# A change to a kernel

A Trainium2 kernel in raw Bass for eight cores. Each change is traced through the code before it is run; then its result is given, and at the end why.

## The inputs

The reference program's inputs, by name, type and shape, before any split over the cores:

~~~text
L0_attn_hidden_states: float32 [8, 512, 128]
L0_attn_Wq: float32 [128, 128]
L0_attn_bq: float32 [128]
L0_attn_Wk: float32 [128, 128]
L0_attn_bk: float32 [128]
L0_attn_Wv: float32 [128, 128]
L0_attn_bv: float32 [128]
L0_attn_Wo: float32 [128, 128]
L0_attn_bo: float32 [128]
L0_attn_dist_emb: float32 [73, 8]
L0_ffn_Win: float32 [128, 64]
L0_ffn_bin_: float32 [64]
L0_ffn_W1: float32 [64, 16]
L0_ffn_b1: float32 [64, 16]
L0_ffn_W2: float32 [64, 16]
L0_ffn_b2: float32 [64]
L0_ffn_Wout: float32 [64, 128]
L0_ffn_bout: float32 [128]
~~~

## The kernel

This version passes the check below. Lines that stand in the diff are not repeated here, as marked.

~~~python
from contextlib import ExitStack
import numpy as np
import concourse.bass as bass
from concourse import mybir
from concourse.bass_utils import run_bass_kernel_spmd
F32 = mybir.dt.float32
F16 = mybir.dt.float16
ALU = mybir.AluOpType
ACT = mybir.ActivationFunctionType
AX_X = mybir.AxisListType.X
NCORES = 8
L, H = 512, 128
NH, D = 16, 8
LEFT, RIGHT = 64, 8
NPOS = LEFT + RIGHT + 1
M, INNER = 64, 16
P = 128
LT = L // P
LN_EPS = 1e-5
SCALE = float(D) ** -0.5
VW = 16
GQ = 16
NPAIR = L // GQ
HG = NH // 2
CH = 64
NCH = L // CH
GC = CH // GQ
BQ = 32
NEXP = NCH * LT
# ... lines 30 to 37 stand in the diff
KW = KL + L
KT0 = RTILE - RBEG
TW = KW - KT0
TL = L - RTILE
YOFF = P + LEFT - J
YL = YOFF + P
YROFF = -J
# ... lines 45 to 58 stand in the diff
AHEAD = 8
ROW, SUMS, TURN, OUT = range(4)
def events():
    ev = [(GC * c + GC - 1 if c in (0, NCH - 1) else GC * c + GC, ROW, c) for c in range(NCH)]
    for lt in range(LT):
        done = AHEAD + 2 * LT * lt + 2 * LT + 1
        ev += [(done + 1, SUMS, lt), (done + 2, TURN, lt), (done + 3, OUT, lt)]
    return sorted(ev)
EVENTS = events()
NSTEP = EVENTS[-1][0] + 1
def ring_slots():
    pair, event, n = {}, {}, 0
    for k in range(NSTEP):
        if k < NPAIR:
            pair[k] = n
            n += 2
        for step, what, i in EVENTS:
            if step == k:
                event[what, i] = n
                n += 1
    return pair, event
PAIR_SLOT, EVENT_SLOT = ring_slots()
def in_band(rt, first, n):
    lt = first // P
    if rt == lt:
        return True
    if rt < lt:
# ... lines 86 to 94 stand in the diff
        def pb(name, shape):
            return ctx.enter_context(nc.psum_tensor(name, shape, F32))
        def sem(name):
            return ctx.enter_context(nc.semaphore(name))
        base = sb("base", [P, LT, H])
        ew = sb("ew", [P, E_END])
# ... lines 101 to 107 stand in the diff
        std = sb("std", [P, LT])
        tmp = sb("tmp", [P, 3, LT])
        rstd = sb("rstd", [P, LT])
# ... lines 111 to 118 stand in the diff
        kl = sb("kl", [P, TW], F16)
        bqc = sb("bqc", [P, NH, NBLK], F16)
# ... lines 121 to 129 stand in the diff
        rden = sb("rden", [P, NH])
        onorm = sb("onorm", [P, NH, D])
        oT = sb("oT", [P, P])
        mcol = sb("mcol", [P, NCH, 2, GC])
        mrow = sb("mrow", [2 * GC, 2, P], F16)
        rows = sb("rows", [P, H])
        s_in = sb("s_in", [P, L // 2])
        relu = sb("relu", [P, INNER, L // 2])
        gT = sb("gT", [P, L // 2])
        ps_a = pb("ps_a", [P, NA, L])
        ps_b = pb("ps_b", [P, 4, L])
        ps_o = pb("ps_o", [P, L])
        ident = ew[:, E_ID:E_ID + P]
# ... lines 143 to 154 stand in the diff
        a_full, a_free, b_full, e_done = sem("a_full"), sem("a_free"), sem("b_full"), sem("e_done")
        p_done, o_free, s_rec = sem("p_done"), sem("o_free"), sem("s_rec")
        r_full, g_mul, g_add, d_out = sem("r_full"), sem("g_mul"), sem("g_add"), sem("d_out")
# ... lines 158 to 195 stand in the diff
                    sp.wait_ge(a_free, EVENT_SLOT[OUT, n] + 1)
                    sp.dma_start(out[n * P:(n + 1) * P], base[:, n]).then_inc(d_out, 16)
# ... lines 198 to 240 stand in the diff
                    nc.gpsimd.tensor_tensor(relu[:, n - 8:n], relu[:, n - 8:n], w2[:, n - 8:n], ALU.mult).then_inc(g_mul, 1)
                pool.wait_ge(g_mul, 2)
                for i in range(NADD):
                    n = INNER >> i + 1
                    if i:
                        pool.wait_ge(g_add, i)
                    nc.gpsimd.tensor_tensor(relu[:, 0:n], relu[:, 0:n], relu[:, n:2 * n], ALU.add).then_inc(g_add, 1)
                pool.wait_ge(g_add, NADD)
                nc.gpsimd.tensor_scalar(gT[:], relu[:, 0], 1.0, col(COL_B2), ALU.mult, ALU.add).then_inc(g_add, 1)
                pool.wait_ge(c_xn, LT)
                pool.wait_ge(c_rows, 1)
                nc.gpsimd.tensor_tensor(base[:], base[:], rows[:].unsqueeze(1).broadcast_to([P, LT, H]), ALU.add).then_inc(c_base, 1)
            @block.tensor
            def _(pe):
                def max_pair(p):
                    n = PAIR_SLOT[p]
# ... lines 257 to 263 stand in the diff
                        if k1 > k0:
                            for s, bank in order:
                                rows64 = slice(64 * s, 64 * s + 64)
                                w = bd[rows64].rearrange("p b h j u -> p (b h j) u")[:, :, p]
                                nc.tensor.matmul(ps_a[:, bank, k0:k1], w, kh[rows64, off + k0:off + k1], start=(k0 == 0), stop=True,
                                                 skip_group_check=True, tile_position=(64 * s, 0))
                    for s, bank in order[::-1]:
                        for b in range(GQ // J):
# ... lines 272 to 280 stand in the diff
                    lt = c * CH // P
                    k0 = RTILE * (rt - 1) if rt > lt else TL + P * rt
                    y0 = YL + P * rt + YROFF if rt > lt else P * rt + YOFF
                    if i >= 2:
# ... lines 285 to 302 stand in the diff
                        pe.wait_ge(o_free, lt)
                    pe.wait_ge(e_done, LT * (2 * lt + 1) + rt + 1)
                    for h in range(NH):
                        m = nc.tensor.matmul(ps_o[32 * (h % 4):32 * (h % 4) + VW, h // 4 * P:(h // 4 + 1) * P], vrow[:, rt, h],
                                             prob[:, lt % 2, rt, :, h], start=(rt == 0 and h < 4), stop=(rt == LT - 1),
                                             skip_group_check=True, tile_position=(0, 32 * (h % 4)))
                    m.then_inc(p_done, 1)
                def event(what, i):
                    n = EVENT_SLOT[what, i]
                    ps = ps_a[:, n % NA]
                    if n >= NA:
                        pe.wait_ge(a_free, n + 1 - NA)
                    if what == ROW:
                        pe.wait_ge(a_free, PAIR_SLOT[GC * i + GC - 1] + 2)
                        m = nc.tensor.transpose(ps[0:2 * GC, 0:P], mcol[:, i].rearrange("p s g -> p (s g)"), ident)
                    if what == SUMS:
                        pe.wait_ge(o_free, i + 1)
                        for qd in range(4):
                            m = nc.tensor.transpose(ps[:, qd * P:(qd + 1) * P], osb[:, qd * P:(qd + 1) * P], ident)
                    if what == TURN:
                        pe.wait_ge(a_free, EVENT_SLOT[SUMS, i] + 1)
                        m = nc.tensor.transpose(ps[:, 0:P], onorm[:].rearrange("p h d -> p (h d)"), ident)
                    if what == OUT:
                        pe.wait_ge(a_free, EVENT_SLOT[TURN, i] + 1)
                        pe.wait_ge(g_add, NADD + 1)
                        nc.tensor.matmul(ps[:, 0:P], oT[:], lw[:, L_WO:L_WO + H], start=True, stop=False)
                        o = L_WOUT + i // 2 * H
                        m = nc.tensor.matmul(ps[:, 0:P], gT[:, i % 2 * P:(i % 2 + 1) * P], lw[:, o:o + H], start=False, stop=True)
                    m.then_inc(a_full, 1)
                pe.wait_ge(d_early, 16)
                for n in range(LT):
                    pe.wait_ge(c_xn, n + 1)
                    nc.tensor.transpose(ps_b[:, n, 0:P], xn[:, n], ident).then_inc(t_full, 1)
                pe.wait_ge(c_xTa, 2)
# ... lines 337 to 376 stand in the diff
                        values(i // (2 * LT), i % (2 * LT))
                    for step, what, i in EVENTS:
                        if step == k and what != ROW:
                            event(what, i)
            @block.vector
            def _(dve):
                def event(what, i):
                    n = EVENT_SLOT[what, i]
                    ps = ps_a[:, n % NA]
                    dve.wait_ge(a_full, n + 1)
                    if what == ROW:
                        if i >= 2:
                            dve.wait_ge(d_m[i % 2], 16 * GC * (i // 2))
                        nc.vector.tensor_copy(mrow[:, i % 2].rearrange("u (h b j) -> u h b j", h=HG, j=J),
                                              ps[0:2 * GC, 0:P].rearrange("u (b h j) -> u h b j", h=HG, j=J)).then_inc(a_free, 1)
                    if what == SUMS:
                        sums = ps.rearrange("p (h i) -> p h i", h=NH)
                        nc.vector.reciprocal(rden[:], sums[:, :, D]).then_inc(s_rec, 1)
# ... lines 395 to 409 stand in the diff
                for n in range(LT):
                    m = nc.vector.bn_stats(stats[:, n], base[:, n])
                m.then_inc(c_stats, 1)
                dve.wait_ge(c_stats, 1)
                for n in range(LT):
                    m = nc.vector.bn_aggr(mv[:, n], stats[:, n])
                m.then_inc(c_stats, 1)
                dve.wait_ge(c_stats, 2)
                nc.vector.tensor_scalar(var[:], mv[:, :, 1], LN_EPS, None, ALU.add).then_inc(c_var, 1)
                dve.wait_ge(c_var, 2)
                nc.vector.reciprocal(tmp[:, 0], std[:]).then_inc(c_rstd, 1)
                dve.wait_ge(c_rstd, 1)
                nc.vector.scalar_tensor_tensor(out=tmp[:, 1], in0=tmp[:, 0], scalar=-0.5, in1=tmp[:, 0], op0=ALU.mult, op1=ALU.mult).then_inc(c_rstd, 1)
                dve.wait_ge(c_rstd, 2)
                nc.vector.tensor_tensor(tmp[:, 2], tmp[:, 1], var[:], ALU.mult).then_inc(c_rstd, 1)
                dve.wait_ge(c_rstd, 3)
                nc.vector.scalar_tensor_tensor(out=rstd[:], in0=tmp[:, 2], scalar=1.5, in1=tmp[:, 0], op0=ALU.add, op1=ALU.mult).then_inc(c_rstd, 1)
                dve.wait_ge(c_rstd, 4)
                for n in range(LT):
                    nc.vector.tensor_scalar(xn[:, n], base[:, n], mv[:, n, 0:1], rstd[:, n:n + 1], ALU.subtract, ALU.mult).then_inc(c_xn, 1)
                for n in (1, 3):
# ... lines 431 to 461 stand in the diff
                        for i, s in enumerate((1, 0)):
                            dve.wait_ge(a_full, n + i + 1)
                            nc.vector.tensor_reduce(mcol[:, k // GC, s, k % GC:k % GC + 1], ps_a[:, (n + i) % NA], AX_X, ALU.max,
                                                    negate=True).then_inc(a_free, 1)
                    for step, what, i in EVENTS:
                        if step == k:
                            event(what, i)
            @block.scalar
            def _(act):
                act.dma_start(ew[:], early).then_inc(d_early, 16)
                act.wait_ge(d_early, 16)
                nc.scalar.activation(warm[:, 0:1], ew[:, E_ID:E_ID + 1], ACT.Sqrt)
                act.wait_ge(c_var, 1)
                nc.scalar.activation(std[:], var[:], ACT.Sqrt).then_inc(c_var, 1)
# ... lines 476 to 504 stand in the diff
                act.wait_ge(d_late, 16)
                for k in range(INNER):
                    nc.scalar.activation(relu[:, k], s_in[:], ACT.Relu, bias=lw[:, L_B1 + k:L_B1 + k + 1],
                                         scale=lw[:, L_W1 + k:L_W1 + k + 1]).then_inc(r_full, 1)
                def take_sums(lt):
                    act.wait_ge(p_done, LT * (lt + 1))
                    if lt:
                        act.wait_ge(a_free, EVENT_SLOT[SUMS, lt - 1] + 1)
                    nc.scalar.copy(osb[:], ps_o[:]).then_inc(o_free, 1)
                for i in range(NEXP):
                    c, rt = i // LT, i % LT
                    lt = c * CH // P
                    act.wait_ge(b_full, i + 1)
# ... lines 518 to 525 stand in the diff
def lay_out(a):
    def f(name):
# ... lines 528 to 548 stand in the diff
    shapes = (("x", [L, H]), ("early", [P, E_END]), ("late", [P, L_END]), ("toep_raw", [P, YLEN]))
    ins = [nc.dram_tensor(n, s, F32, kind="ExternalInput").ap() for n, s in shapes]
    build(nc, *ins, nc.dram_tensor("out", [L, H], F32, kind="ExternalOutput").ap())
    return nc
def kernel(**inputs):
    hidden = np.asarray(inputs["L0_attn_hidden_states"])
    weights = lay_out(inputs)
    per_core = [{"x": np.ascontiguousarray(hidden[c]), **weights} for c in range(NCORES)]
    r = run_bass_kernel_spmd(build_program(), per_core, core_ids=list(range(NCORES)))
    return np.stack([r.results[c]["out"] for c in range(NCORES)])
~~~

## The check

Each version is built for the chip and then run in the instruction-level simulator with its race detector on. The run must end, and the outputs must be finite and agree with the reference within bounds. A version can fail by a data race, a semaphore race, a deadlock, NaN or inf, wrong values, a read of memory that it has not written, or a refusal by the build. The simulator fills memory that was never written with NaN and refuses most reads of bytes that still belong to an earlier tile.

## Change 1, to the kernel above

~~~diff
--- before.py
+++ after.py
@@ -30,8 +30,8 @@
 J = 4
 NBLK = L // J
 CB = CH // J
-ROWS = 3 * J * D
-U0 = 2 * J * D
+PARTS = 4
+MROW = 3 * 2 * D
 RBEG = GQ + RIGHT
 RTILE = P
 KR, KL = 0, L - RBEG
@@ -45,14 +45,15 @@
 YR = P + J
 YLEN = YL + YR
 E_WQ, E_WK, E_ID, E_COL = 0, H, 2 * H, 3 * H
-COL_BQ, COL_BK, COL_EL, COL_ER, COL_BIN, COL_B2 = range(6)
-NCOL = 6
+COL_BQ, COL_BK, COL_EL, COL_ER, COL_BIN, COL_B2, COL_BV = range(7)
+NCOL = 7
 E_M4 = E_COL + NCOL
 E_M8 = E_M4 + J
-E_END = E_M8 + HG
+E_TL, E_TR, E_LO, E_NLO = (E_M8 + HG + n for n in range(4))
+E_END = E_M8 + HG + 4
 L_WV, L_WO, L_WIN, L_WOUT = 0, H, 2 * H, 2 * H + M
 L_ROW = L_WOUT + 2 * H
-L_W1 = L_ROW + 3 * H
+L_W1 = L_ROW + 2 * H
 L_B1, L_W2 = L_W1 + INNER, L_W1 + 2 * INNER
 L_END = L_W1 + 3 * INNER
 NA = 3
@@ -86,9 +87,8 @@
         return rt * P + P - 1 > first - LEFT
     return rt * P < first + n - 1 + RIGHT
 def build(nc, x, early, late, toep_raw, out):
-    qj_d = [nc.dram_tensor(f"q_blocks_{n}", [J, D, NH, NBLK], F16, kind="Internal").ap() for n in ("hi", "lo")]
-    qn_d = [nc.dram_tensor(f"q_heads_{n}", [4, 4, D, L], F16, kind="Internal").ap() for n in ("hi", "lo")]
-    k_d = [nc.dram_tensor(f"keys_{n}", [4, 32, TW], F16, kind="Internal").ap() for n in ("hi", "lo")]
+    q_d = [nc.dram_tensor(f"q_heads_{n}", [2, 4, 2, D, L], F16, kind="Internal").ap() for n in ("hi", "lo")]
+    k_d = [nc.dram_tensor(f"keys_{n}", [2, 4, 2 * D, TW], F16, kind="Internal").ap() for n in ("hi", "lo")]
     with ExitStack() as ctx:
         def sb(name, shape, dt=F32):
             return ctx.enter_context(nc.sbuf_tensor(name, shape, dt))
@@ -101,7 +101,8 @@
         lw = sb("lw", [P, L_END])
         traw = sb("traw", [P, YLEN])
         toep = sb("toep", [P, YLEN], F16)
-        colc = sb("colc", [P, 3])
+        tlow = sb("tlow", [P, YLEN], F16)
+        colc = sb("colc", [P, 5])
         stats = sb("stats", [P, LT, 6])
         mv = sb("mv", [P, LT, 2])
         var = sb("var", [P, LT])
@@ -111,8 +112,6 @@
         warm = sb("warm", [P, 2])
         xn = sb("xn", [P, LT, H])
         xT = sb("xT", [P, L])
-        qjh = sb("qjh", [P, J, NBLK], F16)
-        qjl = sb("qjl", [P, J, NBLK], F16)
         qnh = sb("qnh", [P, L], F16)
         qnl = sb("qnl", [P, L], F16)
         kh = sb("kh", [P, KW], F16)
@@ -121,9 +120,11 @@
         bq3 = sb("bq3", [P, NBLK, NH, J], F16)
         m4h = sb("m4h", [P, J], F16)
         qbh = sb("qbh", [P, GQ // J, J, NPAIR], F16)
+        qbl = sb("qbl", [P, GQ // J, J, NPAIR], F16)
+        sel = sb("sel", [P, 2, NH, PARTS, D], F16)
         bd = sb("bd", [P, GQ // J, HG, J, NPAIR], F16)
         kst = sb("kst", [P, 4, TW], F16)
-        qbd = sb("qbd", [P, 4, 4, L], F16)
+        qbd = sb("qbd", [P, 4, 2, L], F16)
         vrow = sb("vrow", [P, LT, NH, VW])
         prob = sb("prob", [P, 2, LT, P // BQ, NH, BQ])
         osb = sb("osb", [P, L])
@@ -143,12 +144,13 @@
         def col(n):
             return ew[:, E_COL + n:E_COL + n + 1]
         d_x, d_early, d_late, d_toep = sem("d_x"), sem("d_early"), sem("d_late"), sem("d_toep")
-        d_bqc, d_kst, d_qbd = [sem(f"d_bqc{a}") for a in range(3)], sem("d_kst"), sem("d_qbd")
-        d_qj, d_qn, d_k = ([sem(f"{n}_{x}") for x in ("hi", "lo")] for n in ("d_qj", "d_qn", "d_k"))
+        d_kst, d_qbd = sem("d_kst"), sem("d_qbd")
+        d_q, d_k = ([sem(f"{n}_{x}") for x in ("hi", "lo")] for n in ("d_q", "d_k"))
         c_stats, c_var, c_rstd, c_col, c_xn = sem("c_stats"), sem("c_var"), sem("c_rstd"), sem("c_col"), sem("c_xn")
         t_full, c_xTa, c_xTd = sem("t_full"), sem("c_xTa"), sem("c_xTd")
-        q_full, k_full, v_full, s_full = sem("q_full"), sem("k_full"), sem("v_full"), sem("s_full")
-        c_qh, c_ql, c_kh, c_kl, c_toep, c_toepl = (sem(n) for n in ("c_qh", "c_ql", "c_kh", "c_kl", "c_toep", "c_toepl"))
+        q_full, k_full, v_full, s_full, b_sel = sem("q_full"), sem("k_full"), sem("v_full"), sem("s_full"), sem("b_sel")
+        c_qn, c_qnl, c_qbl, c_kh, c_kl, c_toep, c_toepl = (sem(n) for n in ("c_qn", "c_qnl", "c_qbl", "c_kh", "c_kl", "c_toep", "c_toepl"))
+        c_sel, c_bqc = sem("c_sel"), sem("c_bqc")
         c_v, c_s, c_base, c_rows, c_m4 = sem("c_v"), sem("c_s"), sem("c_base"), sem("c_rows"), sem("c_m4")
         c_qb, c_bd, c_qbd0, c_kst0, c_po = sem("c_qb"), sem("c_bd"), sem("c_qbd0"), sem("c_kst0"), sem("c_po")
         c_bq0, c_bqp = sem("c_bq0"), sem("c_bqp")
@@ -158,38 +160,35 @@
         d_m = [sem("d_m0"), sem("d_m1")]
         NQDMA = 12
         NADD = INNER.bit_length() - 1
-        def store_blocks(eng, x, src):
-            for j in range(J):
-                eng.dma_start(qj_d[x][j].rearrange("d h b -> h d b"), src[:, j]).then_inc(d_qj[x], 16)
-        def load_blocks(eng, a, x):
-            eng.dma_start(bqc[32 * a:32 * a + 32], qj_d[x].rearrange("j d h b -> (j d) h b")).then_inc(d_bqc[a], 16)
         def load_diagonal(eng, a, x):
-            for r in range(4):
-                row = 32 * a + 8 * r
-                eng.dma_start(qbd[row:row + D, :, r], qn_d[x][:, r].rearrange("s d q -> d s q")).then_inc(d_qbd, 16)
+            for g in range(2):
+                for r in range(2):
+                    row = 64 * g + 2 * D * a + D * r
+                    eng.dma_start(qbd[row:row + D, :, r], q_d[x][g, :, r].rearrange("s d q -> d s q")).then_inc(d_qbd, 16)
         def load_keys(eng, a, x):
-            eng.dma_start(kst[32 * a:32 * a + 32], k_d[x].rearrange("s r k -> r s k")).then_inc(d_kst, 16)
+            for g in range(2):
+                row = 64 * g + 2 * D * a
+                eng.dma_start(kst[row:row + 2 * D], k_d[x][g].rearrange("s r k -> r s k")).then_inc(d_kst, 16)
         with nc.Block() as block:
             @block.sync
             def _(sp):
                 sp.dma_start(base[:], x.rearrange("(t p) f -> p t f", p=P)).then_inc(d_x, 16)
                 sp.dma_start(traw[:], toep_raw).then_inc(d_toep, 16)
                 sp.dma_start(lw[:], late).then_inc(d_late, 16)
-                sp.wait_ge(c_qh, 1)
-                store_blocks(sp, 0, qjh)
-                sp.wait_ge(d_qj[0], 16 * J)
-                load_blocks(sp, 2, 0)
-                sp.wait_ge(c_ql, 1)
-                store_blocks(sp, 1, qjl)
-                load_blocks(sp, 0, 0)
-                sp.wait_ge(d_qj[1], 16 * J)
-                load_blocks(sp, 1, 1)
+                sp.wait_ge(c_qn, 1)
+                sp.dma_start(q_d[0].rearrange("g s r d q -> (g s r d) q"), qnh[:]).then_inc(d_q[0], 16)
+                sp.wait_ge(c_qnl, 1)
+                sp.dma_start(q_d[1].rearrange("g s r d q -> (g s r d) q"), qnl[:]).then_inc(d_q[1], 16)
+                sp.wait_ge(d_q[0], 16)
+                sp.wait_ge(c_qbd0, 1)
+                load_diagonal(sp, 0, 0)
+                load_diagonal(sp, 1, 0)
+                sp.wait_ge(d_q[1], 16)
+                load_diagonal(sp, 2, 1)
                 for c in range(NCH):
                     sp.wait_ge(a_free, EVENT_SLOT[ROW, c] + 1)
-                    if c == 0:
-                        sp.wait_ge(c_qbd0, 4)
                     for u in range(GC):
-                        dst = bass.AP(qbd, 96 * 16 * L + CH * c + GQ * u, [[16 * L, 1], [L, NH], [1, GQ]])
+                        dst = bass.AP(qbd, MROW * 8 * L + CH * c + GQ * u, [[64 * 8 * L, 2], [L, HG], [1, GQ]])
                         src = bass.AP(mrow, u * 2 * P + c % 2 * P, [[GC * 2 * P, 2], [GQ, HG], [1, GQ]])
                         sp.dma_start(dst, src).then_inc(d_m[c % 2], 16)
                 for n in range(LT):
@@ -198,43 +197,25 @@
                 sp.wait_ge(d_out, 16 * LT)
             @block.gpsimd
             def _(pool):
-                nc.gpsimd.memset(kst[96:P].rearrange("p s k -> p (s k)"), 1.0).then_inc(c_kst0, 1)
-                pool.wait_ge(c_kst0, 1)
-                for s in range(4):
-                    nc.gpsimd.memset(qbd[:, s].rearrange("p r q -> p (r q)").bitcast(F32), 0.0).then_inc(c_qbd0, 1)
+                ones = float(np.array([0x3C003C00], np.uint32).view(np.float32)[0])
+                nc.gpsimd.memset(kst[:].rearrange("p s k -> p (s k)").bitcast(F32), ones).then_inc(c_kst0, 1)
+                nc.gpsimd.memset(sel[:].rearrange("p x h a d -> p (x h a d)").bitcast(F32), 0.0).then_inc(c_sel, 1)
+                nc.gpsimd.memset(qbd[:].rearrange("p s r q -> p (s r q)").bitcast(F32), 0.0).then_inc(c_qbd0, 1)
                 pool.wait_ge(d_early, 16)
                 nc.gpsimd.tensor_copy(m4h[:], ew[:, E_M4:E_M4 + J]).then_inc(c_m4, 1)
+                pool.wait_ge(c_sel, 1)
+                for x, a in ((0, 0), (0, 1), (1, 2)):
+                    nc.gpsimd.tensor_copy(sel[:, x, :, a], ident.rearrange("p (h d) -> p h d", d=D)).then_inc(c_sel, 1)
                 pool.wait_ge(d_late, 16)
-                nc.gpsimd.tensor_tensor(rows[:], lw[:, L_ROW + H:L_ROW + 2 * H], lw[:, L_ROW + 2 * H:L_ROW + 3 * H], ALU.add).then_inc(c_rows, 1)
-                pool.wait_ge(c_qh, 2)
-                pool.dma_start(qn_d[0].rearrange("s r d q -> (s r d) q"), qnh[:]).then_inc(d_qn[0], 16)
-                pool.wait_ge(d_qn[0], 16)
-                pool.wait_ge(c_qbd0, 4)
-                load_diagonal(pool, 0, 0)
-                load_diagonal(pool, 1, 0)
-                pool.wait_ge(c_ql, 2)
-                pool.dma_start(qn_d[1].rearrange("s r d q -> (s r d) q"), qnl[:]).then_inc(d_qn[1], 16)
-                pool.wait_ge(d_qn[1], 16)
-                load_diagonal(pool, 2, 1)
+                nc.gpsimd.tensor_tensor(rows[:], lw[:, L_ROW:L_ROW + H], lw[:, L_ROW + H:L_ROW + 2 * H], ALU.add).then_inc(c_rows, 1)
                 pool.wait_ge(c_m4, 1)
-                def spread(first, r0, r1):
-                    b = slice(first, first + 8)
-                    shape = [r1 - r0, 8, NH, J]
-                    nc.gpsimd.tensor_tensor(bq3[r0:r1, b], bqc[r0:r1, :, b].rearrange("p h b -> p b h").unsqueeze(3).broadcast_to(shape),
-                                            m4h[r0:r1].unsqueeze(1).unsqueeze(1).broadcast_to(shape), ALU.mult).then_inc(c_bqp, 1)
-                for a in range(3):
-                    pool.wait_ge(d_bqc[a], 16)
-                pool.wait_ge(c_rows, 1)
-                for first in (CB, CB + 8):
-                    spread(first, 0, ROWS)
-                pool.wait_ge(c_bqp, 2)
-                for first in (0, 8):
-                    spread(first, 0, U0)
-                pool.wait_ge(c_bqp, 4)
-                for c in range(2, NCH):
-                    for first in (CB * c, CB * c + 8):
-                        spread(first, 0, ROWS)
-                pool.wait_ge(c_bqp, 2 * NCH)
+                pool.wait_ge(c_bqc, 4)
+                for n in range(1, NCH):
+                    for first in (CB * n, CB * n + 8):
+                        b = slice(first, first + 8)
+                        shape = [P, 8, NH, J]
+                        nc.gpsimd.tensor_tensor(bq3[:, b], bqc[:, :, b].rearrange("p h b -> p b h").unsqueeze(3).broadcast_to(shape),
+                                                m4h[:].unsqueeze(1).unsqueeze(1).broadcast_to(shape), ALU.mult).then_inc(c_bqp, 1)
                 w2 = lw[:, L_W2:L_W2 + INNER].unsqueeze(2).broadcast_to([P, INNER, L // 2])
                 for i, n in enumerate((8, INNER)):
                     pool.wait_ge(r_full, n)
@@ -257,7 +238,7 @@
                     if n + 1 >= NA:
                         pe.wait_ge(a_free, n + 2 - NA)
                     if p % GC == 0 and p > 0:
-                        pe.wait_ge(c_bqp, 2 if p == GC else 4 + 2 * (p // GC - 1))
+                        pe.wait_ge(c_bqp, 2 * (p // GC))
                     c1 = min(L, GQ * p + RBEG)
                     order = ((0, (n + 1) % NA), (1, n % NA))
                     for k0, k1, off in ((0, c1, KL), (c1, L, KR - RBEG)):
@@ -272,9 +253,9 @@
                             q0 = GQ * p + J * b
                             k0 = max(0, q0 - LEFT)
                             y = k0 - q0 + YOFF
-                            m = nc.tensor.matmul(ps_a[32 * b:32 * b + 32, bank, k0:c1], bq3[U0:ROWS, q0 // J, HG * s:HG * s + HG].rearrange("p h j -> p (h j)"),
-                                                 toep[U0:ROWS, y:y + c1 - k0], start=False, stop=True, skip_group_check=True,
-                                                 tile_position=(U0, 32 * b))
+                            m = nc.tensor.matmul(ps_a[32 * b:32 * b + 32, bank, k0:c1], bq3[:, q0 // J, HG * s:HG * s + HG].rearrange("p h j -> p (h j)"),
+                                                 toep[:, y:y + c1 - k0], start=False, stop=True, skip_group_check=True,
+                                                 tile_position=(0, 32 * b))
                         m.then_inc(a_full, 1)
                 def exp_unit(i):
                     c, rt = i // LT, i % LT
@@ -285,18 +266,28 @@
                         pe.wait_ge(e_done, i - 1)
                     if rt == 0:
                         pe.wait_ge(d_m[c % 2], 16 * GC * (c // 2 + 1))
-                    banks = [ps_b[:, 2 * (i % 2) + n].rearrange("p (h q) -> p h q", q=BQ) for n in range(2)]
-                    for s in range(4):
-                        for n in range(2):
-                            q0 = CH * c + BQ * n
-                            m = nc.tensor.matmul(banks[n][:, 4 * s:4 * s + 4], kst[:, s, k0:k0 + P], qbd[:, s, :, q0:q0 + BQ],
-                                                 start=(s == 0), stop=True, skip_group_check=True)
-                    for n in range(2):
-                        for b in range(BQ // J):
-                            q0 = CH * c + BQ * n + J * b
-                            if in_band(rt, q0, J):
-                                m = nc.tensor.matmul(banks[n][:, :, J * b:J * b + J], toep[0:ROWS, y0 - q0:y0 - q0 + P],
-                                                     bq3[0:ROWS, q0 // J], start=False, stop=True, skip_group_check=True)
+                    q0, bank = CH * c, 2 * (i % 2)
+                    blocks = [q for q in range(q0, q0 + CH, J) if in_band(rt, q, J)]
+                    if not blocks:
+                        for s in range(4):
+                            for g in range(2):
+                                rows64 = slice(64 * g, 64 * g + 64)
+                                m = nc.tensor.matmul(ps_b[:, bank + g, 2 * CH * s:2 * CH * (s + 1)].rearrange("p (r q) -> p r q", r=2),
+                                                     kst[rows64, s, k0:k0 + P], qbd[rows64, s, :, q0:q0 + CH],
+                                                     start=(s == 0), stop=True, skip_group_check=True, tile_position=(64 * g, 0))
+                    else:
+                        banks = [ps_b[:, bank + n].rearrange("p (h q) -> p h q", q=BQ) for n in range(2)]
+                        for turn in range(2):
+                            for s in range(4):
+                                for g in range(2):
+                                    n = (g + turn) % 2
+                                    rows64, h = slice(64 * g, 64 * g + 64), 8 * g + 2 * s
+                                    m = nc.tensor.matmul(banks[n][:, h:h + 2], kst[rows64, s, k0:k0 + P], qbd[rows64, s, :, q0 + BQ * n:q0 + BQ * (n + 1)],
+                                                         start=(turn == 0 and s == 0), stop=True, skip_group_check=True, tile_position=(64 * g, 0))
+                            for q in blocks[turn * len(blocks) // 2:(turn + 1) * len(blocks) // 2]:
+                                n, at = (q - q0) // BQ, q % BQ
+                                m = nc.tensor.matmul(banks[n][:, :, at:at + J], toep[:, y0 - q:y0 - q + P], bq3[:, q // J],
+                                                     start=False, stop=True, skip_group_check=True)
                     m.then_inc(b_full, 1)
                 def values(lt, rt):
                     if rt == 0 and lt:
@@ -337,40 +328,53 @@
                 pe.wait_ge(c_xTd, 2)
                 nc.tensor.matmul(ps_a[:, 0], ew[:, E_WQ:E_WQ + H], xT[:], start=True, stop=True).then_inc(q_full, 1)
                 nc.tensor.matmul(ps_a[:, 1], ew[:, E_WK:E_WK + H], xT[:], start=True, stop=True).then_inc(k_full, 1)
+                pe.wait_ge(c_sel, 4)
+                for x in range(2):
+                    if x:
+                        pe.wait_ge(c_qbl, 1)
+                    else:
+                        pe.wait_ge(c_qb, 1)
+                    for h in range(NH):
+                        for j in range(J):
+                            o = h % 4 * NBLK
+                            m = nc.tensor.matmul(ps_b[32 * j:32 * j + 32, h // 4, o:o + NBLK].rearrange("p (b u) -> p b u", b=GQ // J),
+                                                 sel[:, x, h].rearrange("p a d -> p (a d)"), (qbl if x else qbh)[:, :, j],
+                                                 start=(x == 0 and h % 4 == 0), stop=True, skip_group_check=True, tile_position=(0, 32 * j))
+                m.then_inc(b_sel, 1)
                 pe.wait_ge(d_late, 16)
-                for n in range(LT):
-                    m = nc.tensor.matmul(ps_b[:, 0, n * P:(n + 1) * P], xT[:, n * P:(n + 1) * P], lw[:, L_WV:L_WV + H],
-                                         start=(n == 0), stop=True, skip_group_check=True)
-                m.then_inc(v_full, 1)
                 for h in range(2):
-                    m = nc.tensor.matmul(ps_b[M * h:M * h + M, 1, 0:L // 2], lw[:, L_WIN:L_WIN + M], xT[:, h * (L // 2):(h + 1) * (L // 2)],
+                    m = nc.tensor.matmul(ps_a[M * h:M * h + M, 2, 0:L // 2], lw[:, L_WIN:L_WIN + M], xT[:, h * (L // 2):(h + 1) * (L // 2)],
                                          start=True, stop=True)
                 m.then_inc(s_full, 1)
                 pe.wait_ge(c_bd, 1)
                 pe.wait_ge(c_kh, 2)
-                pe.wait_ge(c_ql, 2)
-                pe.wait_ge(c_kl, 2)
-                pe.wait_ge(c_toep, 2)
+                pe.wait_ge(c_qbl, 1)
+                pe.wait_ge(c_qnl, 1)
+                pe.wait_ge(c_toepl, 2)
                 pe.wait_ge(c_bq0, 1)
                 for k in range(NSTEP):
+                    if k == 1:
+                        pe.wait_ge(c_bq0, 2)
+                        pe.wait_ge(c_s, 1)
+                        pe.wait_ge(c_kl, 2)
                     if k < NPAIR:
                         max_pair(k)
+                    if k == 1:
+                        pe.wait_ge(c_bqc, 4)
+                        for n in range(LT):
+                            m = nc.tensor.matmul(ps_b[:, 0, n * P:(n + 1) * P], xT[:, n * P:(n + 1) * P], lw[:, L_WV:L_WV + H],
+                                                 start=(n == 0), stop=True, skip_group_check=True)
+                        m.then_inc(v_full, 1)
                     for step, what, i in EVENTS:
                         if step == k and what == ROW:
                             event(what, i)
                     i = k - AHEAD
                     if i == 0:
-                        pe.wait_ge(d_kst, 16 * 3)
-                        pe.wait_ge(c_kst0, 1)
+                        pe.wait_ge(d_kst, 16 * 6)
                         pe.wait_ge(d_qbd, 16 * NQDMA)
-                        pe.wait_ge(c_toepl, 2)
-                        pe.wait_ge(c_bqp, 4)
                         pe.wait_ge(c_v, 1)
-                        pe.wait_ge(c_s, 1)
                         pe.wait_ge(c_po, 1)
                     if 0 <= i < NEXP:
-                        if i % LT == 0 and i > 0:
-                            pe.wait_ge(c_bqp, 4 + 2 * (i // LT - 1))
                         exp_unit(i)
                     i -= LT + 1
                     if 0 <= i < NEXP and i % (2 * LT) < LT:
@@ -395,15 +399,15 @@
                         dve.wait_ge(s_rec, i + 1)
                         nc.vector.tensor_tensor(onorm[:], sums[:, :, 0:D], rden[:].unsqueeze(2).broadcast_to([P, NH, D]), ALU.mult).then_inc(a_free, 1)
                     if what == TURN:
-                        nc.vector.tensor_copy(oT[:], ps[:, 0:P]).then_inc(a_free, 1)
+                        nc.vector.tensor_scalar(oT[:], ps[:, 0:P], col(COL_BV), None, ALU.add).then_inc(a_free, 1)
                     if what == OUT:
                         dve.wait_ge(c_base, 1)
                         nc.vector.tensor_tensor(base[:, i], base[:, i], ps[:, 0:P], ALU.add).then_inc(a_free, 1)
                 nc.vector.memset(vrow[:, :, :, D:VW], 1.0).then_inc(c_po, 1)
                 nc.vector.memset(ps_o[:], 0.0).then_inc(c_po, 1)
                 dve.wait_ge(d_early, 16)
-                nc.vector.tensor_scalar(colc[:, 0:1], col(COL_EL), -1.0, None, ALU.mult).then_inc(c_col, 1)
-                nc.vector.tensor_scalar(colc[:, 1:2], col(COL_ER), -1.0, None, ALU.mult).then_inc(c_col, 1)
+                for n, e in enumerate((E_TL, E_TR)):
+                    nc.vector.tensor_scalar(colc[:, n:n + 1], ew[:, e:e + 1], ew[:, E_NLO:E_NLO + 1], None, ALU.mult).then_inc(c_col, 1)
                 nc.vector.scalar_tensor_tensor(out=colc[:, 2:3], in0=col(COL_ER), scalar=col(COL_EL), in1=col(COL_BK),
                                                op0=ALU.subtract, op1=ALU.add).then_inc(c_col, 1)
                 dve.wait_ge(d_x, 16)
@@ -431,31 +435,33 @@
                     dve.wait_ge(t_full, n + 1)
                     nc.vector.tensor_copy(xT[:, n * P:(n + 1) * P], ps_b[:, n, 0:P]).then_inc(c_xTd, 1)
                 dve.wait_ge(c_toep, 2)
-                for y0, y1, e in ((0, YL, COL_EL), (YL, YLEN, COL_ER)):
-                    nc.vector.scalar_tensor_tensor(out=toep[0:32, y0:y1], in0=traw[0:32, y0:y1], scalar=ew[0:32, E_COL + e:E_COL + e + 1],
-                                                   in1=toep[0:32, y0:y1], op0=ALU.subtract, op1=ALU.subtract).then_inc(c_toepl, 1)
+                for y0, y1, e in ((0, YL, E_TL), (YL, YLEN, E_TR)):
+                    nc.vector.scalar_tensor_tensor(out=toep[:, y0:y1], in0=traw[:, y0:y1], scalar=ew[:, e:e + 1],
+                                                   in1=tlow[:, y0:y1], op0=ALU.subtract, op1=ALU.subtract).then_inc(c_toepl, 1)
                 dve.wait_ge(c_qb, 1)
-                for h in range(HG):
+                for h in range(HG // 2):
+                    nc.vector.tensor_scalar(bd[:, :, h], qbh[:], ew[:, E_M8 + h:E_M8 + h + 1], None, ALU.mult)
+                dve.wait_ge(c_qn, 1)
+                nc.vector.scalar_tensor_tensor(out=qbl[:], in0=ps_a[:, 0].rearrange("p (u b j) -> p b j u", b=GQ // J, j=J), scalar=col(COL_BQ), in1=qbh[:],
+                                               op0=ALU.add, op1=ALU.subtract).then_inc(c_qbl, 1)
+                nc.vector.scalar_tensor_tensor(out=qnl[:], in0=ps_a[:, 0], scalar=col(COL_BQ), in1=qnh[:], op0=ALU.add, op1=ALU.subtract).then_inc(c_qnl, 1)
+                for h in range(HG // 2, HG):
                     m = nc.vector.tensor_scalar(bd[:, :, h], qbh[:], ew[:, E_M8 + h:E_M8 + h + 1], None, ALU.mult)
                 m.then_inc(c_bd, 1)
-                dve.wait_ge(c_qh, 2)
-                nc.vector.scalar_tensor_tensor(out=qjl[:], in0=ps_a[:, 0].rearrange("p (b j) -> p j b", j=J), scalar=col(COL_BQ), in1=qjh[:],
-                                               op0=ALU.add, op1=ALU.subtract).then_inc(c_ql, 1)
-                nc.vector.scalar_tensor_tensor(out=qnl[:], in0=ps_a[:, 0], scalar=col(COL_BQ), in1=qnh[:], op0=ALU.add, op1=ALU.subtract).then_inc(c_ql, 1)
                 dve.wait_ge(c_kh, 2)
                 nc.vector.scalar_tensor_tensor(out=kl[:, 0:TL], in0=ps_a[:, 1, RTILE:L], scalar=colc[:, 2:3], in1=kh[:, KT0:KL],
                                                op0=ALU.add, op1=ALU.subtract).then_inc(c_kl, 1)
+                dve.wait_ge(b_sel, 1)
+                dve.wait_ge(c_m4, 1)
+                for u0, u1 in ((0, 1), (1, GC)):
+                    for u in range(u0, u1):
+                        shape = [P, GQ // J, NH, J]
+                        m = nc.vector.tensor_tensor(bq3[:, u * GQ // J:(u + 1) * GQ // J],
+                                                    ps_b[:].rearrange("p n (h b u) -> p b (n h) u", h=4, b=GQ // J)[:, :, :, u].unsqueeze(3).broadcast_to(shape),
+                                                    m4h[:].unsqueeze(1).unsqueeze(1).broadcast_to(shape), ALU.mult)
+                    m.then_inc(c_bq0, 1)
                 nc.vector.scalar_tensor_tensor(out=kl[:, TL:TW], in0=ps_a[:, 1], scalar=col(COL_BK), in1=kh[:, KL:KW],
                                                op0=ALU.add, op1=ALU.subtract).then_inc(c_kl, 1)
-                dve.wait_ge(d_bqc[2], 16)
-                dve.wait_ge(c_m4, 1)
-                shape = [32, CB, NH, J]
-                nc.vector.tensor_tensor(bq3[U0:ROWS, 0:CB], bqc[U0:ROWS, :, 0:CB].rearrange("p h b -> p b h").unsqueeze(3).broadcast_to(shape),
-                                        m4h[U0:ROWS].unsqueeze(1).unsqueeze(1).broadcast_to(shape), ALU.mult).then_inc(c_bq0, 1)
-                dve.wait_ge(v_full, 1)
-                nc.vector.tensor_tensor(vrow[:, :, :, 0:D], ps_b[:, 0].rearrange("p (n h d) -> p n h d", n=LT, h=NH),
-                                        lw[:, L_ROW:L_ROW + H].unsqueeze(1).broadcast_to([P, LT, H]).rearrange("p n (h d) -> p n h d", h=NH),
-                                        ALU.add).then_inc(c_v, 1)
                 for k in range(NSTEP):
                     if k < NPAIR:
                         n = PAIR_SLOT[k]
@@ -476,29 +482,35 @@
                 nc.scalar.activation(warm[:, 1:2], ew[:, E_ID:E_ID + 1], ACT.Exp)
                 act.wait_ge(d_toep, 16)
                 act.wait_ge(c_col, 2)
-                nc.scalar.activation(toep[:, 0:YL], traw[:, 0:YL], ACT.Identity, bias=colc[:, 0:1], scale=1.0).then_inc(c_toep, 1)
-                nc.scalar.activation(toep[:, YL:YLEN], traw[:, YL:YLEN], ACT.Identity, bias=colc[:, 1:2], scale=1.0).then_inc(c_toep, 1)
+                lo = ew[:, E_LO:E_LO + 1]
+                nc.scalar.activation(tlow[:, 0:YL], traw[:, 0:YL], ACT.Identity, bias=colc[:, 0:1], scale=lo).then_inc(c_toep, 1)
+                nc.scalar.activation(tlow[:, YL:YLEN], traw[:, YL:YLEN], ACT.Identity, bias=colc[:, 1:2], scale=lo).then_inc(c_toep, 1)
                 for n in (0, 2):
                     act.wait_ge(t_full, n + 1)
                     nc.scalar.copy(xT[:, n * P:(n + 1) * P], ps_b[:, n, 0:P]).then_inc(c_xTa, 1)
                 act.wait_ge(q_full, 1)
-                nc.scalar.activation(qjh[:], ps_a[:, 0].rearrange("p (b j) -> p j b", j=J), ACT.Identity, bias=col(COL_BQ), scale=1.0).then_inc(c_qh, 1)
                 nc.scalar.activation(qbh[:], ps_a[:, 0].rearrange("p (u b j) -> p b j u", b=GQ // J, j=J), ACT.Identity, bias=col(COL_BQ),
                                      scale=1.0).then_inc(c_qb, 1)
-                nc.scalar.activation(qnh[:], ps_a[:, 0], ACT.Identity, bias=col(COL_BQ), scale=1.0).then_inc(c_qh, 1)
+                nc.scalar.activation(qnh[:], ps_a[:, 0], ACT.Identity, bias=col(COL_BQ), scale=1.0).then_inc(c_qn, 1)
                 act.wait_ge(k_full, 1)
                 act.wait_ge(c_col, 3)
                 nc.scalar.activation(kh[:, KL:KW], ps_a[:, 1], ACT.Identity, bias=col(COL_BK), scale=1.0).then_inc(c_kh, 1)
                 nc.scalar.activation(kh[:, KR:KL], ps_a[:, 1, RBEG:L], ACT.Identity, bias=colc[:, 2:3], scale=1.0).then_inc(c_kh, 1)
                 act.wait_ge(c_kh, 2)
-                act.dma_start(k_d[0].rearrange("s r k -> (s r) k"), kh[:, KT0:KW]).then_inc(d_k[0], 16)
+                act.dma_start(k_d[0].rearrange("g s r k -> (g s r) k"), kh[:, KT0:KW]).then_inc(d_k[0], 16)
                 act.wait_ge(s_full, 1)
-                nc.scalar.activation(s_in[:], ps_b[:, 1, 0:L // 2], ACT.Identity, bias=col(COL_BIN), scale=1.0).then_inc(c_s, 1)
-                act.wait_ge(c_kl, 2)
-                act.dma_start(k_d[1].rearrange("s r k -> (s r) k"), kl[:]).then_inc(d_k[1], 16)
+                nc.scalar.activation(s_in[:], ps_a[:, 2, 0:L // 2], ACT.Identity, bias=col(COL_BIN), scale=1.0).then_inc(c_s, 1)
                 act.wait_ge(d_k[0], 16)
+                act.wait_ge(c_kst0, 1)
                 load_keys(act, 0, 0)
                 load_keys(act, 2, 0)
+                act.wait_ge(c_bq0, 2)
+                for n in range(4):
+                    nc.scalar.copy(bqc[:, 4 * n:4 * n + 4].rearrange("p h (u b) -> p h b u", b=GQ // J), ps_b[:, n].rearrange("p (h b u) -> p h b u", h=4, b=GQ // J)).then_inc(c_bqc, 1)
+                act.wait_ge(c_kl, 2)
+                act.dma_start(k_d[1].rearrange("g s r k -> (g s r) k"), kl[:]).then_inc(d_k[1], 16)
+                act.wait_ge(v_full, 1)
+                nc.scalar.copy(vrow[:, :, :, 0:D], ps_b[:, 0].rearrange("p (n h d) -> p n h d", n=LT, h=NH)).then_inc(c_v, 1)
                 act.wait_ge(d_k[1], 16)
                 load_keys(act, 1, 1)
                 act.wait_ge(c_s, 1)
@@ -518,8 +530,13 @@
                     if lt >= 2:
                         act.wait_ge(p_done, LT * (lt - 2) + rt + 1)
                     q = c % 2 * 2
-                    nc.scalar.activation(prob[:, lt % 2, rt, q:q + 2], ps_b[:, 2 * (i % 2):2 * (i % 2) + 2].rearrange("p n (h q) -> p n h q", q=BQ),
-                                         ACT.Exp, scale=SCALE).then_inc(e_done, 1)
+                    dst = prob[:, lt % 2, rt, q:q + 2]
+                    src = ps_b[:, 2 * (i % 2):2 * (i % 2) + 2].rearrange("p n m -> p (n m)")
+                    if any(in_band(rt, first, J) for first in range(c * CH, c * CH + CH, J)):
+                        dst, src = dst.rearrange("p n h q -> p (n h q)"), src
+                    else:
+                        dst, src = dst.rearrange("p n h q -> p h n q"), src.rearrange("p (h n q) -> p h n q", n=2, q=BQ)
+                    nc.scalar.activation(dst, src, ACT.Exp, scale=SCALE).then_inc(e_done, 1)
                     if i % (2 * LT) == 1 and i > 1:
                         take_sums(i // (2 * LT) - 1)
                 take_sums(LT - 1)
@@ -528,21 +545,25 @@
         return np.asarray(a[name])
     emb = f("L0_attn_dist_emb")
     p = np.arange(P)
+    part = p // D % PARTS
+    low = (part == 1).astype(np.float32)
     early = np.concatenate([
         f("L0_attn_Wq").T, f("L0_attn_Wk").T, np.eye(P, dtype=np.float32),
         f("L0_attn_bq")[:, None], f("L0_attn_bk")[:, None], emb[0][p % D][:, None], emb[NPOS - 1][p % D][:, None],
         f("L0_ffn_bin_")[p % M][:, None], f("L0_ffn_b2")[p % M][:, None],
-        (p[:, None] // D % J == np.arange(J)).astype(np.float32),
-        (p[:, None] // D % HG == np.arange(HG)).astype(np.float32)], axis=1)
+        f("L0_attn_bv")[:, None], (p[:, None] // 32 == np.arange(J)).astype(np.float32),
+        (p[:, None] // D % HG == np.arange(HG)).astype(np.float32),
+        np.where(part < 3, emb[0][p % D], 0)[:, None], np.where(part < 3, emb[NPOS - 1][p % D], 0)[:, None],
+        low[:, None], -low[:, None]], axis=1)
     wout = np.zeros((P, 2, H), np.float32)
     for h in range(2):
         wout[M * h:M * h + M, h] = f("L0_ffn_Wout")
-    rows = [np.broadcast_to(f(n)[None], (P, H)) for n in ("L0_attn_bv", "L0_attn_bo", "L0_ffn_bout")]
+    rows = [np.broadcast_to(f(n)[None], (P, H)) for n in ("L0_attn_bo", "L0_ffn_bout")]
     inner = [np.concatenate([f(n)] * 2, axis=0) for n in ("L0_ffn_W1", "L0_ffn_b1", "L0_ffn_W2")]
     late = np.concatenate([f("L0_attn_Wv").T, f("L0_attn_Wo").T, f("L0_ffn_Win"), wout.reshape(P, 2 * H), *rows, *inner], axis=1)
     y = np.concatenate([np.arange(YL) - YOFF, np.arange(YR) - YROFF])
-    at = np.clip(y[None] - (p // D % J)[:, None], -LEFT, RIGHT) + LEFT
-    raw = emb[at, (p % D)[:, None]]
+    at = np.clip(y[None] - (p // 32)[:, None], -LEFT, RIGHT) + LEFT
+    raw = np.where(part[:, None] < 3, emb[at, (p % D)[:, None]], 0).astype(np.float32)
     return {n: np.ascontiguousarray(v) for n, v in (("early", early), ("late", late), ("toep_raw", raw))}
 def build_program():
     nc = bass.Bass("TRN2", target_bir_lowering=False)
~~~

### Trace

1. Hunks in order.
- Constants: ROWS/U0 become PARTS, MROW=48; new columns COL_BV, E_TL, E_TR, E_LO, E_NLO; L_ROW shrinks to two rows.
- DRAM: qj_d/qn_d become q_d; k_d is reshaped.
- SBUF: tlow, qbl, sel added; qjh/qjl dropped; qbd halved; colc widened to 5.
- Semaphores: c_qn, c_qnl, c_qbl, c_sel, c_bqc, b_sel, d_q replace older ones.
- SP: two stores, three load_diagonal calls, mrow DMA over two partitions.
- Pool: memsets of kst, sel, qbd; sel copies; bq3 for n=1..7.
- PE max_pair: full-row bq3/toep. exp_unit: 64-row tiles in two layouts.
- PE prologue: selection matmuls into ps_b, s matmul moved to ps_a bank 2, V matmul moved to k == 1, pre-loop waits changed.
- DVE: COL_BV in TURN, toep from tlow, qbl, first bq3 blocks from PSUM, kl split around them.
- ACT: tlow, qbh, qnh, bqc copies, vrow copy, exp source layouts.
- lay_out: matching tables.

2. Selection matmuls. `sel[:, x, :, a]` gets ident viewed as [P,16,8]; the matrix for head h is 128 x 32, nonzero at p=8h+d. Parts 0 and 1 take hi, part 2 takes lo, part 3 is zero. The output for j is at partitions 32j..32j+31, bank h//4, columns 128*(h%4). `start=(x == 0 and h % 4 == 0)` clears each bank x quadrant once: h=0, 4, 8, 12 for each of four quadrants. Every later write lies in disjoint columns, and x=1 adds to columns x=0 wrote. The accumulate rules hold. The old readers of ps_b (xT copies) are closed by `c_xTa` 2 and `c_xTd` 2.

3. Who fills sel before the matmuls? The memset gives c_sel 1, Pool waits for 1, three copies raise it to 4, and PE waits `c_sel, 4`. Only full completion meets that.

4. First bq3 blocks. DVE waits b_sel and c_m4, then u=0 writes blocks 0..3 and gives c_bq0 1; u=1..3 write blocks 4..15 and give 2. The view `p b (n h) u` merges n (stride 512) and h (stride 128, four of them), so it is regular. Only one tensor input is in PSUM; m4h is in SBUF. ACT copies ps_b only after `c_bq0, 2`, so ACT and DVE do not meet in a bank. Pool reads bqc after `c_bqc, 4`.

5. c_bqp counts. Pool gives two increments for each n=1..7, 14 in all. PE waits `2 * (p // GC)`: p=4 needs 2 (n=1), p=16 needs 8, p=28 needs 14. The removed waits in exp_unit: unit i runs at k=i+8, so its c is k//4-2, and the earlier pair wait on the same PE stream covers it.

6. V matmul. At k == 1 PE waits c_bqc 4 and, earlier in that step, c_bq0 2; all readers of ps_b bank 0 are done. ACT copies vrow after v_full, and exp_unit(0) is behind c_v 1.

7. Key and query loads. SP issues 3 x 4 loads into qbd, equal to NQDMA 12; the zero memset is waited as c_qbd0 1. ACT issues 3 x 2 loads into kst, equal to the `16 * 6` PE waits, after c_kst0. Rows used are 64g+0..47; the maximum goes to row 64g+48, against kst ones; rows 49..63 of qbd stay 0. The mrow DMA destination steps partitions only in dim 0 (48 and 112), as the Trainium skill's DMA page demands.

8. The ps_a banks at the start of the loop. Bank 0 holds q, bank 1 holds k, bank 2 holds s. Which readers are still pending when max_pair(0) begins? PAIR_SLOT[0] is 0, so `order = ((0, (n + 1) % NA), (1, n % NA))` gives bank 1 for s=0 and bank 0 for s=1. The test `if n + 1 >= NA` is 1 >= 3, false, so there is no a_free wait, and `p > 0` is false as well.
Bank 0 readers: qbh and qnh on ACT, qbl and qnl on DVE. PE waits c_qbl and c_qnl, and DVE waited c_qb and c_qn before those. Closed.
Bank 1 readers: kh twice (c_kh 2, waited); kl[:, 0:TL] and kl[:, TL:TW] on DVE.

9. The kl reads. The diff removes `pe.wait_ge(c_kl, 2)` from before the loop and places it under `if k == 1:`. DVE order is: first kl instruction, wait b_sel, bq3 u=0 with c_bq0 to 1, bq3 u=1..3 with c_bq0 to 2, then `kl[:, TL:TW]` with `in0=ps_a[:, 1]` and c_kl to 2. PE passes its last pre-loop wait at `c_bq0, 1`. At k=0 the `k == 1` block is skipped and max_pair(0) runs, its first matmuls writing `ps_a[:, 1, k0:k1]` over columns 0..c1 and c1..L, the whole bank.
Does some other pre-loop wait imply the second kl? c_bd, c_kh, c_qbl, c_qnl and c_toepl are all incremented before it, and c_bq0 1 comes four DVE instructions before it. None orders it.

10. So at k=0 TensorE overwrites bank 1 while VectorE still has to read the keys there. DVE has three bq3 instructions to finish before that read, so the matmul normally lands first: kl would then be computed from scores instead of keys, and overlap is a bank collision as the PSUM page describes. The order is missing on every schedule, so the race detector has an unordered write and read of the same bytes.

11. Does bank 2 have the same flaw? Pair 1 takes slots 2 and 3, banks 2 and 0; `c_s` 1 at k == 1 precedes it. Closed. Only c_kl was moved one pair too late.

12. Remaining places. toep is fully written by two DVE instructions after c_toep 2, and PE waits c_toepl 2. Exp unit banks: without band, group g writes bank+g in (h, 64 q) order and ACT reads `p (h n q)` in step; with band, both halves write (h, q) per bank. In the banded branch the two row tiles write different banks within each s, and `turn` swaps them after the first blocks. Different row tiles into one bank also follow one another at the swap, with the full-row toep matmuls between where the half of `blocks` is nonempty; this is a lesser doubt.
Deadlock: the V matmul needs c_bqc, which needs c_bq0, s_full and d_k; all precede it. No cycle appears. Shrinking qbd saves 8 KiB per partition, more than sel, qbl and bookkeeping add, so space is not in question.

13. Weighing. The tables, counts and layouts agree where printed. The certain fault is the unordered pair of step 9: PE write of ps_a bank 1 at k=0 against the DVE read for kl[:, TL:TW]. Wrong values would follow from it, but the race is met first. The forecast is that the check stops with a data race in PSUM.

Verdict before the run: it fails with a data race (chance of passing: 4 in 100).

### Result

The version failed with a data race.

~~~text
PsumBankConflict: PSUM bank conflict (core 0): PE WRITE(ps_a) and the earlier DVE READ(ps_a) both use PSUM bank 1, partitions 0-31, and nothing orders them: the earlier instruction is DVE instruction #42 and engine PE is only synchronized with DVE instructions through #38.
Prior Instruction I-1753 : DVE TensorScalarPtr out=[dt.float16@kl_set+384:[[896, 128], [1, 512]]] in=[dt.float32@ps_a_set+512:[[1536, 128], [1, 512]], dt.float32@ew_set+385:[[407, 128], [1, 1]], dt.float16@kh_set+488:[[1000, 128], [1, 512]]] op0=AluOpType.add reverse0=False op1=AluOpType.subtract reverse1=False apply_transpose=False is_tensor_scalar_addr=False is_scalar_tensor_tensor=True is_tensor_tensor_scan=False negate_second_output=False  update:S[c_kl]++1
Current Instruction I-318 :  PE Matmult out=[dt.float32@ps_a_set+512:[[1536, 128], [1, 24]]] in=[dt.float16@kh_set+488:[[1000, 64], [1, 24]], dt.float16@bd_set:[[4096, 64], [32, 128]]] start_tensor_calc=True stop_tensor_calc=True tile_size=(64, 128) tile_position=(0, 0) 
~~~

## Trying a fix

Step 9 found this fault: DVE #42 is the kl[:, TL:TW] instruction that raises c_kl to 2, and the PE Matmult into bank 1 over 24 columns is max_pair(0). The c_bq0 wait covers DVE only through #38, so the c_kl wait must precede the loop.

~~~diff
--- before.py
+++ after.py
@@ -353,9 +353,9 @@
                 pe.wait_ge(c_toepl, 2)
                 pe.wait_ge(c_bq0, 1)
+                pe.wait_ge(c_kl, 2)
                 for k in range(NSTEP):
                     if k == 1:
                         pe.wait_ge(c_bq0, 2)
                         pe.wait_ge(c_s, 1)
-                        pe.wait_ge(c_kl, 2)
                     if k < NPAIR:
                         max_pair(k)
~~~

With c_kl at 2 before the loop, both kl reads of bank 1 finish before max_pair(0) writes it. DVE reaches the second kl instruction before its own loop and needs only b_sel and c_m4 beyond earlier waits, so no cycle appears. No count or tile changes. The remaining risk is a fault hidden behind the first, in the row-tile layouts or the loads, which look consistent where printed. Chance of passing: 88 in 100.

The patched version failed with a data race.

~~~text
PsumBankConflict: PSUM bank conflict (core 0): PE WRITE(ps_b) and the earlier PE WRITE(ps_b) both use PSUM bank 4, partitions 0-31, and nothing orders them: the earlier instruction is PE instruction #258 and engine PE is only synchronized with PE instructions through #237. PSUM collision: two Tensor Engine matmuls from different row tiles (stationary operands at SBUF partitions 64 and 0, tiling mode 64x128) write the same PSUM bank quadrant (partitions 0-127 and 0-127) without ordering. The PE array runs different row tiles of one tiling mode concurrently; on trn2 this is NRT error 1004 (PSUM_COLLISION) at 4 or more fp32 columns per matmul and silently wrong sums at 1-2 columns. Order the two with a semaphore wait, or put them on different banks. (neuron-cc's scheduler fences such pairs, in a pass concourse does not run; Tile serializes the accesses to each PSUM bank.)
[cut]
~~~

### A second try, on top of the first

The run no longer reports the first fault; a second one that it hid now shows. Counted from the printed code, 250 TensorE instructions precede exp_unit(0), so #258 is its eighth: turn 0, s=3, g=1, on rows 64 to 127, into ps_b index 1, PSUM bank 4. Turn 1 then sends g=0, on rows 0 to 63, into that same bank. The toep matmuls between are eight for bank 3 and carry no semaphore, and PE is synchronized only through #237, the end of pair 7. The swap by `(g + turn) % 2`, doubted in step 12, set it off. Each banded unit needs a completion wait between its turns. The last turn 0 matmul can signal, since matmuls complete in order. Other bank reuse already waits on e_done or a_free.

~~~diff
--- before.py
+++ after.py
@@ -151,5 +151,5 @@
         q_full, k_full, v_full, s_full, b_sel = sem("q_full"), sem("k_full"), sem("v_full"), sem("s_full"), sem("b_sel")
         c_qn, c_qnl, c_qbl, c_kh, c_kl, c_toep, c_toepl = (sem(n) for n in ("c_qn", "c_qnl", "c_qbl", "c_kh", "c_kl", "c_toep", "c_toepl"))
-        c_sel, c_bqc = sem("c_sel"), sem("c_bqc")
+        c_sel, c_bqc, t_turn = sem("c_sel"), sem("c_bqc"), sem("t_turn")
         c_v, c_s, c_base, c_rows, c_m4 = sem("c_v"), sem("c_s"), sem("c_base"), sem("c_rows"), sem("c_m4")
         c_qb, c_bd, c_qbd0, c_kst0, c_po = sem("c_qb"), sem("c_bd"), sem("c_qbd0"), sem("c_kst0"), sem("c_po")
@@ -258,4 +258,5 @@
                                                  tile_position=(0, 32 * b))
                         m.then_inc(a_full, 1)
+                turned = []
                 def exp_unit(i):
                     c, rt = i // LT, i % LT
@@ -279,4 +280,8 @@
                         banks = [ps_b[:, bank + n].rearrange("p (h q) -> p h q", q=BQ) for n in range(2)]
                         for turn in range(2):
+                            if turn:
+                                turned.append(i)
+                                m.then_inc(t_turn, 1)
+                                pe.wait_ge(t_turn, len(turned))
                             for s in range(4):
                                 for g in range(2):
~~~

Each banded unit adds one increment on its last turn 0 matmul, and the list length gives the matching cumulative count, so PE waits only for work already issued and cannot deadlock. Both banks are then ordered before their row tiles swap. The increment never shares a matmul with b_full, because turn 1 always issues more. One semaphore is added. What remains is a later hidden fault, such as a load or a value error beyond the point reached. Chance of passing: 86 in 100.

The patched version passed the check.

The run confirms both orders: c_kl reaches 2 before the loop, and t_turn separates the turns. It is a cure as far as the check shows; the patched version was not run on a chip. It gives up the split of the first bq3 products, since c_kl at 2 comes after all four u. Moving `kl[:, TL:TW]` ahead of `dve.wait_ge(b_sel, 1)` would keep that split (not tried). The second try's sentence that other bank reuse "already waits on e_done or a_free" is too narrow: the first reuse of banks filled before or early in the loop is guarded by other waits, such as those on c_bqc, c_v, c_s and c_kl.

## Why change 1 failed

Two rules decide the case. By the message and the PSUM page of the Trainium skill, two engines may not touch one bank × quadrant unordered. In the kernel before the change, `pe.wait_ge(c_kl, 2)` stood ahead of the step loop and protected the keys in bank 1.

By the second message and the same page, matmuls of different row tiles of one tiling mode may not write one bank × quadrant unordered. Program order on TensorE is not enough for them, and full-row matmuls between did not count as an order either. The old exp_unit was safe because each of its matmuls started at row 0. The change split kst and qbd into tiles at rows 0 and 64 and swapped their banks inside a unit. A wait on a completed matmul or an explicit drain orders the two turns.

A run on a chip could go wrong: overlap raises `PSUM_COLLISION`, and a late read takes scores for keys (not run).

The trace in hindsight. The forecast was right about the first fault, and steps 8 to 10 decided it. One clause is not borne out: step 10 says that the matmul "normally lands first", but the message calls the DVE read the earlier access.

Step 12's doubt about different row tiles in one bank at the swap was the second fault, not a lesser matter. It leaned on "the full-row toep matmuls between". In the first unit the toep matmuls of turn 0 all go to the other bank, and the detector took them for no order. Step 13's "The certain fault" therefore named one of two. Step 11 holds: bank 2 kept its layout in the patched version, and no run reported it.

To carry over. When a wait is moved later past the first trip of a PSUM ring, work out which banks that trip writes and check that every earlier reader of them is covered, directly or through a chain of waits, by a wait that still precedes it. When row tiles of one tiling mode trade banks, look for a completion wait between their writes; queue order does not serve.
